# A change to a kernel

A Trainium2 kernel in Tile. Each change is traced through the code before it is run; then its result is given, and at the end why.

## The kernel

This version passes the check below. Parts that the changes do not touch are left out, as marked.

~~~python
import math
from contextlib import ExitStack
import concourse.bass as bass
import concourse.tile as tile
from concourse import mybir
from concourse._compat import with_exitstack
from concourse.bass import ds
from concourse.masks import make_identity
F32 = mybir.dt.float32
I32 = mybir.dt.int32
AF = mybir.ActivationFunctionType
ALU = mybir.AluOpType
AX = mybir.AxisListType
PSUM = bass.MemoryType.PSUM
DRAM = bass.MemoryType.DRAM
P = 128
CH = 56
JB = 7
S, V = 64, 32
F = S + 3 * V
EPS = 1e-5
NEG = -1.0e30
GR = 8
WN = 64
WC = 3
WM = 32
HW = 42
FAR = 1.0e6
R2, R3 = 1.0 / math.sqrt(2.0), 1.0 / math.sqrt(3.0)
def bc(ap, axis, n):
    ap = ap.unsqueeze(axis)
    shape = list(ap.shape)
    shape[axis] = n
    return ap.to_broadcast(shape)
@with_exitstack
def kernel_body(ctx: ExitStack, tc: tile.TileContext, t: dict, out: bass.AP):
    nc = tc.nc
    vec, act, pe, pool = nc.vector, nc.scalar, nc.tensor, nc.gpsimd
    NP = t["x"].shape[0]
    J = NP // P
    NB = J // JB
# ... lines 42 to 49 stand in the diff
    NBLK = -(-(NP + WN) // WN)
    NW0 = -(-NCH // WC)
    NBLK0 = NP // WM
    const = ctx.enter_context(tc.tile_pool(name="const", bufs=1))
    dram = ctx.enter_context(tc.tile_pool(name="dram", bufs=1, space=DRAM))
    ident = const.tile([P, P], F32, name="ident")
    make_identity(nc, ident)
    before = const.tile([P, P], F32, name="before")
# ... lines 58 to 63 left out
        base=0,
# ... lines 65 to 71 left out
    ones = const.tile([P, 1], F32, name="ones")
# ... lines 73 to 77 left out
    def load(pool_, src, rows, cols, name):
        w = pool_.tile([rows, cols], F32, name=name)
        nc.sync.dma_start(w, src)
        return w
# ... lines 82 to 86 left out
    def load_diag(pool_, src, name, scale=1.0):
# ... lines 88 to 92 left out
        if scale != 1.0:
            vec.tensor_scalar(w, w, scale, None, ALU.mult)
        return w
    def load_rows(pool_, src, n, name):
        w = pool_.tile([P, n], F32, name=name)
        nc.sync.dma_start(w, src.rearrange("(o n) -> o n", o=1).to_broadcast([P, n]))
        return w
# ... lines 100 to 112 stand in the diff
    }
    with tc.tile_pool(name="prep", bufs=1) as prep:
        n = NIT * CH
# ... lines 116 to 123 left out
        sh = prep.tile([P, n, 4], F32, name="sh")
# ... lines 125 to 150 left out
        y4 = prep.tile([P, NCH, 4], F32, name="y4")
        vec.tensor_copy(y4, y5[:, :, 0:4])
        with tc.tile_pool(name="prep_ps", bufs=2, space=PSUM) as ps, tc.tile_pool(name="prep_sb", bufs=3) as sb:
            for c in range(0, NCH, 32):
                m = min(32, NCH - c)
                pt = ps.tile([P, P], F32, name="pt")
                pe.transpose(pt[0 : 4 * m, :], y4[:, c : c + m, :].rearrange("p c i -> p (c i)"), ident)
# ... lines 158 to 167 stand in the diff
    win0G = const.tile([WM, NW0], I32, name="win0G")
    win0F = const.tile([P, NW0], F32, name="win0F")
    win0S = const.tile([P, NW0], I32, name="win0S")
    lane0 = const.tile([P, 1], F32, name="lane0")
    head = const.tile([P, 1], F32, name="head")
    with tc.tile_pool(name="win", bufs=1) as sb, tc.tile_pool(name="winp", bufs=1, space=PSUM) as ps:
        ii = sb.tile([P, WN], I32, name="ii")
# ... lines 175 to 182 left out
        d = sb.tile([P, NCH], F32, name="d")
# ... lines 184 to 186 left out
        first = sb.tile([1, NW], F32, name="first")
        vec.tensor_copy(first, d[0:1, :].rearrange("p (w c) -> p w c", c=GR // 2)[:, :, 0])
        pb = ps.tile([P, NW], F32, name="pb")
# ... lines 190 to 196 stand in the diff
            vec.tensor_scalar(winF[q, :], pair[q, :, h], lane[q, :], None, ALU.add)
        vec.tensor_copy(winX, winF)
        r = sb.tile([P, NCH], F32, name="r")
        vec.tensor_sub(
            r.rearrange("p (w c) -> p w c", c=GR // 2), d.rearrange("p (w c) -> p w c", c=GR // 2), bc(base, 2, GR // 2)
        )
        a = sb.tile([P, NCH], F32, name="a")
# ... lines 204 to 213 left out
        pe.matmul(pn, s, ones, start=True, stop=True)
# ... lines 215 to 217 left out
        b0 = sb.tile([1, NW0], F32, name="b0")
# ... lines 219 to 221 left out
        K = tab_n[0]
        vec.memset(hi[0][:, 0:K], -FAR)
        vec.tensor_copy(hi[0][:, K:], b0[:, 0 : NW0 - K])
        step, i = K, 0
# ... lines 226 to 243 left out
        nb = sb.tile([P, NW0], F32, name="nb")
# ... lines 245 to 248 left out
        far = sb.tile([P, NW0], F32, name="far")
# ... lines 250 to 258 left out
        for q in range(WC):
# ... lines 260 to 265 left out
            vec.tensor_scalar(bq, bq, float(WM), None, ALU.is_ge)
            vec.tensor_add(bq, bq, sq)
            vec.tensor_tensor(a[:, q:NCH:WC], bq, bd[:, 0:m], ALU.max)
        vec.tensor_scalar(r, d, float(NP - 1), None, ALU.is_lt)
        vec.tensor_mul(a, a, r)
# ... lines 271 to 276 stand in the diff
            pe.transpose(pt[0:m, :], d[:, c : c + m], ident)
            dt = sb.tile([P, P], F32, name="dt")
            vec.tensor_copy(dt[0:m, :], pt[0:m, :])
            nc.sync.dma_start(late0[c : c + m, :], dt[0:m, :])
        vec.tensor_reduce(s, a, AX.X, ALU.max)
        pe.matmul(pn, s, ones, start=True, stop=True)
        vec.tensor_scalar(n, pn, 1.0, float(NIT), ALU.min, ALU.mult)
# ... lines 284 to 300 left out
        pt = ps.tile([P, 4, P], F32, name="pt", bufs=3)
        pe.transpose(pt[0:S, 0, :], x[:, j, 0:S], ident)
        pe.transpose(pt[0 : 3 * V, 1, :], x[:, j, S:F], ident)
        xt = sb.tile([P, 2, P], F32, name="xt")
# ... lines 305 to 324 left out
        ft = sb.tile([P, 2, JB, F], F32, name="ft")
        for j in range(JB):
            xt = transposed(sb, ps, xn, j)
            po = ps.tile([P, 2, F], F32, name="po")
# ... lines 329 to 334 left out
    def pre(sb, ps, l, w, b, by_node):
# ... lines 336 to 338 left out
        ft = sb.tile([P, JB, F], F32, name="ft1")
        sk = sb.tile([P, JB, 192], F32, name="sk")
        for j in range(JB):
            xt = transposed(sb, ps, x, j)
            po = ps.tile([P, 512], F32, name="po")
# ... lines 344 to 347 left out
            if by_node:
                a = A[:, b * JB + j : b * JB + j + 1]
                vec.tensor_scalar(ft[:, j, :], po[:, 0:F], a, None, ALU.mult)
                vec.tensor_scalar(sk[:, j, 0:sw], po[:, F : F + sw], a, None, ALU.mult)
            else:
                act.copy(ft[:, j, :], po[:, 0:F])
                act.copy(sk[:, j, 0:sw], po[:, F : F + sw])
        s = slice(b * JB, (b + 1) * JB)
        nc.sync.dma_start(node_rows(feat[l + 1][0:NP, :])[:, s, :], ft)
# ... lines 357 to 395 stand in the diff
        tb = tables_of(sb, 0, b).rearrange("p k j (h w) -> p k (j h) w", h=4)
        mx = sb.tile([P, JB * 4], F32, name="mx")
        vec.tensor_reduce(mx, tb[:, :, :, 41].rearrange("p k m -> p m k"), AX.X, ALU.max)
        sc = sb.tile([P, K, JB * 4], F32, name="sc")
        for k in range(K):
            vec.tensor_sub(sc[:, k], tb[:, k, :, 41], mx)
        act.activation(sc, sc, AF.Exp)
# ... lines 403 to 417 left out
            po = ps.tile([P, 512], F32, name="po")
# ... lines 419 to 424 left out
        o, _ = summed(sb, ps, l, w, b)
# ... lines 426 to 456 left out
    def products(sb, f, w, sh, y, tp, G, cross=True):
        fs, fv = f[:, :, 0:S], f[:, :, S:F].rearrange("p g (i c) -> p g i c", i=3)
        vb = tp[:, :, (96 if cross else 97) :].rearrange("p g (i c) -> p g i c", i=3)
        def ws(lo, n):
            return w[:, :, lo : lo + n]
        def wv(lo):
            return bc(w[:, :, lo : lo + V], 2, 3)
        if w is None:
            vec.tensor_mul(tp[:, :, 0:S], fs, y.to_broadcast([P, G, S]))
            vec.tensor_mul(vb[:, :, :, S : S + V], fv, bc(y.to_broadcast([P, G, V]), 2, 3))
            ts = fs
        else:
            u = f
            if y is not None:
                u = sb.tile([P, G, F], F32, name="u_y0", bufs=1)
                vec.tensor_mul(u, f, y.to_broadcast([P, G, F]))
            vec.tensor_mul(tp[:, :, 0:S], u[:, :, 0:S], ws(0, S))
            uv = u[:, :, S:F].rearrange("p g (i c) -> p g i c", i=3)
            vec.tensor_mul(vb[:, :, :, S : S + V], uv, wv(128))
            ts = sb.tile([P, G, S], F32, name="u_ts", bufs=1)
            vec.tensor_mul(ts, fs, ws(S, S))
        vec.tensor_mul(vb[:, :, :, 0:S], bc(ts, 2, 3), bc(sh[:, :, 0:3], 3, S))
        d = sb.tile([P, G, 3, V], F32, name="u_d", bufs=1)
        vec.tensor_mul(d, fv, bc(sh[:, :, 0:3], 3, V))
        vec.tensor_add(d[:, :, 0, :], d[:, :, 0, :], d[:, :, 1, :])
        if w is None:
            vec.tensor_add(tp[:, :, S:96], d[:, :, 0, :], d[:, :, 2, :])
        else:
            vec.tensor_add(d[:, :, 0, :], d[:, :, 0, :], d[:, :, 2, :])
            vec.tensor_mul(tp[:, :, S:96], d[:, :, 0, :], ws(160, V))
        if not cross:
            return
        if w is not None:
            q = sb.tile([P, G, 3, V], F32, name="u_q", bufs=1)
            vec.tensor_mul(q, fv, wv(192))
        else:
            q = fv
        e = sb.tile([P, G, 3, V], F32, name="u_e", bufs=1)
        vec.tensor_mul(d[:, :, 0:2, :], q[:, :, 1:3, :], bc(sh[:, :, 2:4], 3, V))
        vec.tensor_mul(d[:, :, 2, :], q[:, :, 0, :], bc(sh[:, :, 1], 2, V))
        vec.tensor_mul(e[:, :, 0, :], q[:, :, 2, :], bc(sh[:, :, 1], 2, V))
        vec.tensor_mul(e[:, :, 1:3, :], q[:, :, 0:2, :], bc(sh[:, :, 2:4], 3, V))
        vec.tensor_sub(vb[:, :, :, 96:128], d, e)
    def gather(o, table, idx):
        pool.indirect_dma_start(
            out=o,
            out_offset=None,
            in_=table,
            in_offset=bass.IndirectOffsetOnAxis(ap=idx, axis=0),
        )
# ... lines 507 to 512 left out
    def scatter_rows(sb, same, idx_f, scat, g, G):
# ... lines 514 to 516 left out
        vec.tensor_reduce(k, m, AX.X, ALU.add)
        vec.tensor_scalar(k, k, 0.0, None, ALU.is_equal)
        s = slice(g * G, (g + 1) * G)
        r = sb.tile([P, G], F32, name="row", bufs=1)
# ... lines 521 to 614 stand in the diff
        e = sb.tile([P, H * P], F32, name="e", bufs=3)
        for h in range(2):
            nc.sync.dma_start(e[h * S : (h + 1) * S, :], e_at(h))
        same = same_rows(sb, srow, src)
        scat = sb.tile([P, GR], I32, name="scat")
        scatter_rows(sb, same, src, scat, 0, GR)
# ... lines 621 to 629 left out
            on = sb.tile([P, H, 2, WN], F32, name="on")
# ... lines 631 to 633 left out
            pt = ps.tile([P, 512], F32, name="ph", bufs=1)
# ... lines 635 to 637 left out
        ph = ps.tile([P, H * P], F32, name="ph", bufs=1)
        pe.matmul(ph, w["w1"], e, start=True, stop=True)
        hid = sb.tile([P, H * P], F32, name="hid")
# ... lines 641 to 654 left out
        for c in range(GR):
            pa = ps.tile([P, 480], F32, name="pa", bufs=2)
            pe.matmul(pa, same[:, c, :], tp[:, c, :], start=True, stop=True)
            o = sb.tile([P, 480], F32, name="o", bufs=4)
            act.copy(o, pa)
            pool.indirect_dma_start(
                out=tabs[1][(g * GR + c) % K][:, :],
                out_offset=bass.IndirectOffsetOnAxis(ap=scat[:, c : c + 1], axis=0),
                in_=o,
# ... lines 664 to 711 stand in the diff
            ai = sb.tile([P, 1], I32, name="ai")
            vec.tensor_copy(ai, at)
            vec.tensor_scalar(at, at, float(WN), None, ALU.add)
# ... lines 715 to 726 stand in the diff
    def crossed(o, x, n, eng):
        b = x.rearrange("p c i (j k) -> p c (i j) k", k=V)
        for k, (p, q) in enumerate(((7, 5), (2, 6), (3, 1))):
            eng.tensor_tensor(o[:, 0:n, k, 96:P], b[:, 0:n, p, :], b[:, 0:n, q, :], ALU.subtract)
    class Window0:
        def __init__(self, w, sb, ps, n, yr, at, gi, y, rows, ids, node_idx, dst, tps):
            self.w, self.sb, self.ps, self.n = w, sb, ps, n
            self.yr, self.at = yr, at
            self.gi, self.y, self.ids, self.node_idx, self.dst = gi, y, ids, node_idx, dst
            self.rows, self.tps = rows, tps
        def load(self):
            sb, n = self.sb, self.n
            self.f = sb.tile([P, WC, F], F32, name="f", bufs=5)
            self.fw = sb.tile([WM, F], F32, name="fw", bufs=5)
            for c in range(n):
                yield gather(self.f[:, c, :], feat[0][:, :], self.gi[:, c : c + 1])
            gather(self.fw, feat[1][:, :], self.node_idx)
            self.dn = sb.tile([P, WC * P], self.dst.dtype, name="dn", bufs=3)
            nc.sync.dma_start(self.dn[:, 0 : n * P], self.dst.to_broadcast([P, n * P]))
        def masks(self):
            sb, e = self.sb, self.n * P
            self.on = sb.tile([P, WC * P], F32, name="on", bufs=3)
# ... lines 749 to 758 left out
        def weights(self):
            n, w = self.n, self.w
            self.wy = self.ps.tile([P, 4, 512], F32, name="wy", bufs=1)
            half, c0 = self.at
            for c in range(n):
                for i in range(4):
                    q = slice(i * 32, (i + 1) * 32)
                    pe.matmul(
                        self.wy[:, i, c * F : (c + 1) * F],
                        self.yr[q, (c0 + c) * P : (c0 + c + 1) * P],
                        w["rbf"][q, half, :],
                        start=True,
                        stop=True,
                    )
# ... lines 773 to 780 left out
            x = self.sb.tile([P, WC, 3, 3 * V], F32, name="x1", bufs=2)
# ... lines 782 to 792 left out
            x = self.sb.tile([P, WC, 3, 3 * V], F32, name="x2", bufs=2)
# ... lines 794 to 808 left out
            self.xt[c] = self.sb.tile([P, 4, P], F32, name="xt", bufs=3)
# ... lines 810 to 832 left out
            self.sc = sb.tile([P, WC, 4], F32, name="sc", bufs=2)
# ... lines 834 to 865 left out
        def sums(self, c):
            if c == 0:
                self.pa = self.ps.tile([P, 481], F32, name="m", bufs=1)
            pe.matmul(self.pa, self.p[:, c * P : (c + 1) * P], self.m2[:, c, 0:481], start=c == 0, stop=c == self.n - 1)
            if c == self.n - 1:
                self.a = self.sb.tile([P, 481], F32, name="a", bufs=4)
                act.copy(self.a, self.pa)
# ... lines 873 to 902 left out
        def write(self, table):
            pool.indirect_dma_start(
                out=table[:, :],
                out_offset=bass.IndirectOffsetOnAxis(ap=self.rows, axis=0),
                in_=self.row,
                in_offset=None,
            )
# ... lines 910 to 925 left out
    def edge_loop0(w, res):
        with tc.tile_pool(name="sb0", bufs=1) as sb, tc.tile_pool(name="ps0", bufs=1, space=PSUM) as ps:
            def rotating(name, k, first):
                ts = [sb.tile([P, WC, 512], F32, name=f"{name}{i}") for i in range(k)]
                for x in ts:
                    vec.memset(x[:, :, 480:512], 0.0)
                    if first:
                        vec.memset(x[:, :, 480:481], first)
# ... lines 934 to 945 stand in the diff
                    return lambda *_: iter(())
            ws, yr = [], None
            with tc.manual_schedule():
                for s in range(NW0 + 10):
                    def at(lag):
                        return ws[s - lag] if 0 <= s - lag < NW0 else none()
                    new = none()
                    if s < NW0:
                        c0 = s * WC
# ... lines 955 to 1009 left out
        with ExitStack() as c2:
# ... lines 1011 to 1014 left out
            si = io.tile([P, CH], I32, name="si")
# ... lines 1016 to 1026 left out
            gi = sb.tile([WM, 1], I32, name="gi")
            vec.tensor_copy(gi, at_[0:WM, :])
            ri = sb.tile([P, 1], I32, name="ri")
# ... lines 1030 to 1039 left out
            for c0 in range(0, CH, WC):
# ... lines 1041 to 1076 left out
                x.write(tabs[0][0])
    def resident(wp):
        si = wp.tile([P, NIT, CH], I32, name="r_src")
        nc.sync.dma_start(si, t["src_col"].rearrange("(a p) c -> p a c", p=P))
        sf = wp.tile([P, NCH], F32, name="r_srcf")
        vec.tensor_copy(sf, si.rearrange("p a c -> p (a c)"))
        di = wp.tile([P, NIT, CH], I32, name="r_dst")
# ... lines 1084 to 1098 stand in the diff
        vec.tensor_copy(y5[:, :, 4:5], y5[:, :, 0:1])
        return {
            "src": si.rearrange("p a c -> p (a c)"),
            "srcf": sf,
            "rel": rel,
            "y": y5,
        }
# ... lines 1106 to 1113 stand in the diff
                "beta_s": load_rows(wp, t["L0_gnn_beta_s"], S, "beta_s"),
                "s": [load(wp, t["L0_gnn_Ws_src"], S, S, "ws_src"), load(wp, t["L0_gnn_Ws_dst"], S, S, "ws_dst")],
                "v": [load_diag(wp, t["L0_gnn_Wv_src"], "wv_src"), load_diag(wp, t["L0_gnn_Wv_dst"], "wv_dst")],
# ... lines 1117 to 1145 left out
            pt = ps.tile([P, 4, P], F32, name="pt", bufs=3)
# ... lines 1147 to 1149 left out
            po = ps.tile([P, 2, F], F32, name="po")
# ... lines 1151 to 1163 left out
            vec.tensor_scalar(cs[S:96, :], cs[S:96, :], R3, None, ALU.mult)
            vec.tensor_scalar(cv[96:P, :], cv[96:P, :], R2, None, ALU.mult)
            vec.tensor_scalar(ls, ls, cs, 0.5, ALU.mult, ALU.mult)
            vec.tensor_scalar(lv, lv, cv, 0.5, ALU.mult, ALU.mult)
# ... lines 1168 to 1174 stand in the diff
        w1, w2 = {1: ("W_fc1", "W_fc2"), 2: ("Wfc1", "Wfc2"), 3: ("fc_w1", "fc_w2")}[l]
        nin, wn = (16, 192) if l == 2 else (64, 224)
        a = wp.tile([2 * nin, P], F32, name="w1")
        vec.memset(a, 0.0)
        b = wp.tile([P, wn], F32, name="w2")
# ... lines 1180 to 1192 stand in the diff
            os = load_scaled(wp, t[n + "W_out_s"], 96, 96, "os", 1.0 / 32.0)
            ov = load_scaled(wp, t[n + "W_out_v"], P, V, "ov", 1.0 / 32.0)
            return [(0, 96, os, 0, True, True)] + [(96 + i * P, P, ov, 96 + i * V, True, True) for i in range(3)]
# ... lines 1196 to 1199 left out
        rows = 448 if l == 2 else 640
# ... lines 1201 to 1203 left out
        def put(row, src, lo, scale=None):
            m, c = src.shape
            while m:
                k, p = row // P, row % P
                q = min(m, P - p)
                at = big[p : p + q, k, lo : lo + c]
# ... lines 1210 to 1212 left out
                src, row, m = src[q:, :], row + q, m - q
# ... lines 1214 to 1217 left out
        def vectors(row, a, b, i, sign=1.0):
            put(row, wv[a:b, :], vat + i * V, None if sign == 1.0 else sign)
        scalars(0, 0, S)
# ... lines 1221 to 1237 stand in the diff
    def node_weights(wp, l):
        s8, s32 = 0.125, 1.0 / math.sqrt(32.0)
        fs, fv, ks, kv, a, b = {
# ... lines 1241 to 1250 left out
    for l in (1, 2, 3):
        with tc.tile_pool(name=f"w{l}", bufs=1) as wp:
            with tc.tile_pool(name=f"nodes{l}", bufs=2) as sb, tc.tile_pool(
                name=f"nodes{l}p", bufs=2, space=PSUM
            ) as ps:
# ... lines 1256 to 1266 left out
                we = edge_weights(wp, l)
                for b in range(NB):
                    if l == 1:
                        post0(sb, ps, w0, b)
                    elif l == 2:
                        post_gated(sb, ps, 1, wo, b)
# ... lines 1273 to 1279 stand in the diff
        wo = out_weights(wp, 3)
        for b in range(NB):
            post_gated(sb, ps, 3, wo, b)
            s = slice(b * JB, (b + 1) * JB)
# ... lines 1284 to 1303 left out
    def padded(a, rows, value=0):
# ... lines 1305 to 1335 left out
    res = np.empty((n, F), got.dtype)
    res[:, order] = got[:n]
    return res
~~~

## The check

Each version is built for the chip and then run in the instruction-level simulator with its race detector on. The run must end, and the outputs must be finite and agree with the reference within bounds. A version can fail by a data race, a semaphore race, a deadlock, NaN or inf, wrong values, a read of memory that it has not written, or a refusal by the build. The simulator fills memory that was never written with NaN and refuses most reads of bytes that still belong to an earlier tile. Tile gives a tile its slot at its first write; tiles of one tag take their slots in the order in which the code first writes them, while other ready work may be reordered; a deadlock over slots is found when the kernel is built.

## Change 1, to the kernel above

~~~diff
--- before.py
+++ after.py
@@ -42,8 +42,7 @@
     E = t["src_row"].shape[1]
     NIT = E // (P * CH)
     TRASH = NP
-    ZR = -(-(NP + P) // (NIT * P))
-    NROWS = NIT * ZR * P
+    NROWS = NP + P
     NCH = NIT * CH
     NG = NCH // GR
     NW = 2 * NG
@@ -100,13 +99,14 @@
     late = dram.tile([NIT * P, CH], F32, name="late")
     sh_l1 = dram.tile([NIT * P, CH * 4], F32, name="sh_l1")
     late0 = dram.tile([NCH, P], F32, name="late0")
+    late0e = dram.tile([NIT * P, CH], F32, name="late0e")
     y_rows = dram.tile([NCH * 4, P], F32, name="y_rows")
     feat = [dram.tile([NROWS if i in (1, 2) else NP, F], F32, name=f"feat{i}") for i in range(5)]
     skip_w = {1: 192, 2: 160, 3: 192}
     skip = {l: dram.tile([NP, w], F32, name=f"skip{l}") for l, w in skip_w.items()}
     tab_n = {0: 2, 1: 3, 2: 2, 3: 2}
-    tab_w = {0: HW, 1: 480, 2: 449, 3: 640}
-    tab_r = {0: 4 * (NP + P), 1: NROWS, 2: NROWS, 3: NROWS}
+    tab_w = {0: HW, 1: 480, 2: 161, 3: 160}
+    tab_r = {0: 4 * (NP + P), 1: NROWS, 2: 4 * (NP + P), 3: 4 * (NP + P)}
     tabs = {
         l: [dram.tile([tab_r[l], tab_w[l]], F32, name=f"tab{l}_{k}") for k in range(tab_n[l])]
         for l in range(4)
@@ -158,10 +158,11 @@
                 yt = sb.tile([P, P], F32, name="yt")
                 act.copy(yt[0 : 4 * m, :], pt[0 : 4 * m, :])
                 nc.sync.dma_start(y_rows[4 * c : 4 * (c + m), :], yt[0 : 4 * m, :])
-    winS = const.tile([WN, NW], I32, name="winS")
     winX = const.tile([P, NG], I32, name="winX")
     winF = const.tile([P, NG], F32, name="winF")
     iota_n = const.tile([P, WN], F32, name="iota_n")
+    zeros = const.tile([P, 2560], F32, name="zeros")
+    vec.memset(zeros, 0.0)
     lane = const.tile([P, 1], F32, name="lane")
     todo = const.tile([1, 1], I32, name="todo")
     todo0 = const.tile([1, 1], I32, name="todo0")
@@ -190,7 +191,6 @@
         pe.matmul(pb, one, first, start=True, stop=True)
         base = sb.tile([P, NW], F32, name="base")
         vec.tensor_copy(base, pb)
-        vec.tensor_scalar(winS, base[0:WN, :], lane[0:WN, :], None, ALU.add)
         pair = base.rearrange("p (g h) -> p g h", h=2)
         for h in range(2):
             q = slice(h * WN, (h + 1) * WN)
@@ -271,6 +271,7 @@
         vec.tensor_scalar(d, d, FAR, None, ALU.add)
         vec.tensor_mul(d, d, a)
         vec.tensor_scalar(d, d, -FAR, None, ALU.add)
+        nc.sync.dma_start(late0e.rearrange("(a p) c -> p a c", p=P), d.rearrange("p (a c) -> p a c", a=NIT))
         for c in range(0, NCH, P):
             m = min(P, NCH - c)
             pt = ps.tile([P, P], F32, name="pt")
@@ -357,39 +358,48 @@
         nc.sync.dma_start(node_rows(skip[l])[:, s, :], sk[:, :, 0:sw])
     def tables_of(sb, l, b):
         k = tab_n[l]
-        w = tab_w[l] if l else 4 * HW
-        tb = sb.tile([P, k, JB, w], F32, name="tb", bufs=2 if l == 0 else 1)
+        h = 1 if l == 1 else 4
+        tb = sb.tile([P, k, JB, h * tab_w[l]], F32, name="tb", bufs=2 if l == 0 else 1)
         for i in range(k):
-            view = tabs[l][i][0 : NP if l else 4 * NP, :].rearrange("(p j) w -> p j w" if l else "(p j h) w -> p j (h w)", p=P, j=J)
+            view = tabs[l][i][0 : h * NP, :].rearrange("(p j h) w -> p j (h w)", p=P, j=J)
             eng = nc.sync if i % 2 else nc.scalar
             eng.dma_start(tb[:, i], view[:, b * JB : (b + 1) * JB, :])
         return tb
     def summed(sb, ps, l, w, b):
         tb = tables_of(sb, l, b)
-        for i in range(1, tab_n[l]):
-            vec.tensor_add(tb[:, 0], tb[:, 0], tb[:, i])
+        if l == 2:
+            x = sb.tile([P, JB, 449], F32, name="x2")
+            a, c = (tb[:, i].rearrange("p j (h w) -> p j h w", h=4) for i in range(2))
+            vec.tensor_add(x[:, :, 0:160], a[:, :, 0, 0:160], c[:, :, 0, 0:160])
+            vec.tensor_add(x[:, :, 448], a[:, :, 0, 160], c[:, :, 0, 160])
+            q = x[:, :, 160:448].rearrange("p j (h w) -> p j h w", h=3)
+            vec.tensor_add(q, a[:, :, 1:4, 0:96], c[:, :, 1:4, 0:96])
+        else:
+            for i in range(1, tab_n[l]):
+                vec.tensor_add(tb[:, 0], tb[:, 0], tb[:, i])
+            x = tb[:, 0]
         o = sb.tile([P, JB, 192], F32, name="sums")
         for j in range(JB):
             po = ps.tile([P, 512], F32, name="po")
-            xs, n = [], 0
+            xs_, n = [], 0
             for k in range(0, len(w), 4):
                 part = w[k : k + 4]
                 pt = ps.tile([P, 4, P], F32, name="pt", bufs=3)
                 for q, (lo, m, *_) in enumerate(part):
-                    pe.transpose(pt[0:m, q, :], tb[:, 0, j, lo : lo + m], ident)
+                    pe.transpose(pt[0:m, q, :], x[:, j, lo : lo + m], ident)
                 xt = sb.tile([P, 4, P], F32, name=f"st{k}")
                 if all(m == P for _, m, *_ in part):
                     act.copy(xt[:, 0 : len(part), :], pt[:, 0 : len(part), :])
                 else:
                     for q, (lo, m, *_) in enumerate(part):
                         act.copy(xt[0:m, q, :], pt[0:m, q, :])
-                xs += [xt[0:m, q, :] for q, (lo, m, *_) in enumerate(part)]
-            for x, (lo, m, m_w, at, first, last) in zip(xs, w):
+                xs_ += [xt[0:m, q, :] for q, (lo, m, *_) in enumerate(part)]
+            for xt, (lo, m, m_w, at, first, last) in zip(xs_, w):
                 c = m_w.shape[-1]
-                pe.matmul(po[:, at : at + c], x, m_w, start=first, stop=last)
+                pe.matmul(po[:, at : at + c], xt, m_w, start=first, stop=last)
                 n = max(n, at + c)
             vec.tensor_copy(o[:, j, 0:n], po[:, 0:n])
-        return o, tb[:, 0, :, tab_w[l] - 1]
+        return o, x[:, :, 448] if l == 2 else None
     def post0(sb, ps, w, b):
         x = X[:, b * JB : (b + 1) * JB, :]
         K = tab_n[0]
@@ -521,94 +531,199 @@
         vec.tensor_scalar(r, idx_f[:, s], trash, None, ALU.subtract)
         vec.tensor_mul(r, r, k)
         vec.tensor_scalar(scat[:, s], r, trash, None, ALU.add)
-    def blocks(l):
-        if l == 3:
-            return 13 * V, [
-                [(8, 1, 5, 0)],
-                [(1, 1, 3, 160), (6, 1, 2, 256)],
-                [(0, 1, 3, 320), (5, 2, 2, 416)],
-                [(1, 1, 2, 480), (4, 1, 3, 544)],
-            ]
-        return 10 * V, [[(5, 1, 5, 0)], [(1, 1, 3, 160)], [(0, 1, 3, 256)], [(1, 1, 2, 352), (4, 1, 1, 416)]]
-    def group23(l, w, sb, ps, g, gi, rel, y, e_at, sc):
-        K = tab_n[l]
-        wn = 192 if l == 2 else 224
-        nin = w["nin"]
-        H = GR // 2
-        f = sb.tile([P, GR, F], F32, name="f", bufs=3)
-        for c in range(GR):
-            gather(f[:, c, :], feat[l + 1][:, :], gi[:, c : c + 1])
-        e = sb.tile([2 * nin, H * P], F32, name="e", bufs=3)
-        for h in range(2):
-            nc.sync.dma_start(e[h * nin : (h + 1) * nin, :], e_at(h))
-        on = sb.tile([P, GR, WN], F32, name="on")
-        vec.tensor_tensor(on, bc(rel, 2, WN), bc(iota_n, 1, GR), ALU.is_equal)
-        oy = sb.tile([P, GR, 4, WN], F32, name="oy")
-        vec.tensor_mul(oy, bc(on, 2, 4), bc(y, 3, WN))
-        ph = ps.tile([P, H * P], F32, name="ph", bufs=1)
-        pe.matmul(ph, w["w1"], e, start=True, stop=True)
-        hid = sb.tile([P, H * P], F32, name="hid")
-        act.activation(hid, ph, AF.Silu, scale=w["hs"])
-        ww = sb.tile([P, GR, wn], F32, name="ww")
-        for c in range(0, H, 2):
-            pw = [ps.tile([P, 2, wn], F32, name="pw", bufs=3) for h in range(2)]
-            for k in range(2):
-                for h in range(2):
-                    q = slice(h * S, (h + 1) * S)
-                    pe.matmul(pw[h][:, k, :], hid[q, (c + k) * P : (c + k + 1) * P], w["w2"][q, :], start=True, stop=True)
-            for h in range(2):
-                act.copy(ww[:, h * H + c : h * H + c + 2, :], pw[h])
-        n, parts = blocks(l)
-        pr = sb.tile([P, GR, n], F32, name="pr")
-        fs, fv = f[:, :, 0:S], f[:, :, S:F].rearrange("p g (i c) -> p g i c", i=3)
-        pb = pr.rearrange("p g (b c) -> p g b c", c=V)
-        lo = 8 if l == 3 else 5
-        vec.tensor_mul(pr[:, :, lo * V : lo * V + S], fs, ww[:, :, 0:S])
-        vec.tensor_mul(pr[:, :, V : V + S], fs, ww[:, :, S : 2 * S])
-        vec.tensor_mul(pb[:, :, lo + 2 : lo + 5, :], fv, bc(ww[:, :, 128:160], 2, 3))
-        vec.tensor_mul(pb[:, :, 3:5, :], fv[:, :, 0:3:2, :], bc(ww[:, :, 160:192], 2, 2))
-        vec.tensor_mul(pb[:, :, 0, :], fv[:, :, 1, :], ww[:, :, 160:192])
-        if l == 3:
-            vec.tensor_mul(pb[:, :, 5:8, :], fv, bc(ww[:, :, 192:224], 2, 3))
-        nb = 1 if l == 2 else 2
-        pa = ps.tile([P, nb, 512], F32, name="pa", bufs=2)
-        for c in range(H):
-            for i in range(4):
-                for q, (b0, step, m, at) in enumerate(parts[i]):
-                    bank, col = (at // 320, at % 320) if l == 3 else (0, at)
-                    first = c == 0 and q == 0 and (i == 0 or (l == 3 and i == 2))
-                    for h in range(2):
-                        pe.matmul(
-                            pa[h * WN : (h + 1) * WN, bank, col : col + m * V],
-                            oy[:, h * H + c, i, :],
-                            pb[:, h * H + c, b0 : b0 + (m - 1) * step + 1 : step, :],
-                            start=first,
-                            stop=c == H - 1,
-                            skip_group_check=True,
-                        )
+    class Pair23:
+        BLOCKS = {
+            2: (10, [[(5, 1, 5)], [(0, 1, 3)], [(1, 1, 3)], [(1, 1, 2), (4, 1, 1)]]),
+            3: (13, [[(8, 1, 5)], [(2, 1, 5)], [(0, 1, 5)], [(1, 1, 3), (5, 2, 2)]]),
+        }
+        def __init__(self, l, w, sb, ps, ns, gi, rel, y, e_at, rows, prs):
+            self.l, self.w, self.sb, self.ps, self.ns = l, w, sb, ps, ns
+            self.gi, self.rel, self.y, self.e_at, self.rows, self.prs = gi, rel, y, e_at, rows, prs
+            self.n = sum(ns)
+            self.halves = [h for h in range(2) if ns[h]]
+        def load(self):
+            sb, nin = self.sb, self.w["nin"]
+            self.f = sb.tile([P, 2 * WC, F], F32, name="f", bufs=4)
+            self.e = sb.tile([2 * nin, WC * P], F32, name="e", bufs=4)
+            for h in self.halves:
+                nc.sync.dma_start(self.e[h * nin : (h + 1) * nin, 0 : self.ns[h] * P], self.e_at(h))
+            for c in range(self.n):
+                yield gather(self.f[:, c, :], feat[self.l + 1][:, :], self.gi[:, c : c + 1])
+        def hidden(self):
+            w, m = self.w, self.ns[0] * P
+            ph = self.ps.tile([P, 512], F32, name="pp", bufs=2)
+            k = len(self.halves) * w["nin"]
+            pe.matmul(ph[:, 0:m], w["w1"][0:k, :], self.e[0:k, 0:m], start=True, stop=True)
+            self.hid = self.sb.tile([P, WC * P], F32, name="hid", bufs=2)
+            act.activation(self.hid[:, 0:m], ph[:, 0:m], AF.Silu, scale=w["hs"])
+        def weights(self):
+            w, w_z = self.w["w2"], self.w["w2z"]
+            wn = w.shape[-1]
+            self.ww = self.ps.tile([P, 2 * WC, 256], F32, name="ww", bufs=2)
+            for q in (0, WC + 1, 1, WC + 2, 2, WC):
+                h, c = q // WC, q % WC
+                if c < self.ns[h]:
+                    k = slice(0, P) if q in (2, WC) else slice(h * S, (h + 1) * S)
+                    m = w_z[:, h, :] if q in (2, WC) else w[k, :]
+                    pe.matmul(self.ww[:, q, 0:wn], self.hid[k, c * P : (c + 1) * P], m, start=True, stop=True)
+            if self.l == 2:
+                self.wy = self.sb.tile([P, 2 * WC, 96], F32, name="wy", bufs=2)
+                for c in range(self.n):
+                    act.activation(self.wy[:, c, :], self.ww[:, c, 0:96], AF.Copy, scale=self.y[:, c, 0:1])
+        def places(self):
+            n = self.n
+            self.oy = oy = self.sb.tile([P, 2 * WC, P], F32, name="oy", bufs=3)
+            oy4 = oy.rearrange("p c (i m) -> p c i m", i=4)[:, 0:n]
+            eq = (bc(self.rel, 2, WM), bc(iota_n[:, 0:WM], 1, n), ALU.is_equal)
+            if self.l == 2:
+                vec.tensor_tensor(oy4[:, :, 0, :], *eq)
+                vec.tensor_mul(oy4[:, :, 1:4, :], bc(oy4[:, :, 0, :], 2, 3), bc(self.y[:, :, 1:4], 3, WM))
+            else:
+                on = self.sb.tile([P, 2 * WC, WM], F32, name="on", bufs=2)
+                vec.tensor_tensor(on[:, 0:n], *eq)
+                vec.tensor_mul(oy4, bc(on[:, 0:n], 2, 4), bc(self.y, 3, WM))
+        def products(self):
+            l, n = self.l, self.n
+            self.pr = next(self.prs)
+            pr = self.pr[:, 0:n]
+            f, ww = self.f[:, 0:n], self.ww[:, 0:n]
+            fs, fv = f[:, :, 0:S], f[:, :, S:F].rearrange("p g (i c) -> p g i c", i=3)
+            lo = 8 if l == 3 else 5
+            pb = pr[:, :, 0 : (lo + 5) * V].rearrange("p g (b c) -> p g b c", c=V)
+            wy = ww if l == 3 else self.wy[:, 0:n]
+            def pairs(b0, b1, y, w):
+                vec.tensor_mul(pb[:, :, b0 : b1 + 1 : b1 - b0, :], fv[:, :, 0:3:2, :], bc(w, 2, 2))
+                vec.tensor_mul(pb[:, :, y, :], fv[:, :, 1, :], w)
+            vec.tensor_mul(pr[:, :, lo * V : (lo + 2) * V], fs, wy[:, :, 0:S])
+            vec.tensor_mul(pb[:, :, lo + 2 : lo + 5, :], fv, bc(wy[:, :, S:96], 2, 3))
+            if l == 3:
+                vec.tensor_mul(pr[:, :, 2 * V : 4 * V], fs, ww[:, :, 96:160])
+                pairs(6, 7, 0, ww[:, :, 160:192])
+                pairs(1, 4, 5, ww[:, :, 192:224])
+            else:
+                vec.tensor_mul(pr[:, :, V : 3 * V], fs, ww[:, :, 96:160])
+                pairs(0, 4, 3, ww[:, :, 160:192])
+        def sums(self, h):
+            nb, parts = self.BLOCKS[self.l]
+            m = nb * V + (self.l == 2)
+            pa = self.ps.tile([P, 512], F32, name="pp", bufs=2)
+            for c in range(self.ns[h]):
+                q = h * WC + c
+                pe.matmul(pa[:, 0:m], self.oy[:, q, :], self.pr[:, q, 0:m], start=c == 0, stop=c == self.ns[h] - 1)
+            if h == 0:
+                self.o = [None] * 2
+            o = self.o[h] = self.sb.tile([P, tab_w[self.l]], F32, name="o", bufs=8)
+            for i, ps_ in enumerate(parts):
+                q, at = slice(i * WM, (i + 1) * WM), 0
+                for b0, step, k in ps_:
+                    e = k * V + (self.l == 2 and i == 0)
+                    if step == 1:
+                        act.copy(o[q, at : at + e], pa[q, b0 * V : b0 * V + e])
+                    else:
+                        x = pa[q, 0 : nb * V].rearrange("p (b c) -> p b c", c=V)
+                        act.copy(o[q, at : at + e].rearrange("p (b c) -> p b c", c=V), x[:, b0 : b0 + (k - 1) * step + 1 : step, :])
+                    at += k * V
+        def write(self, h, op=ALU.bypass):
+            pool.indirect_dma_start(
+                out=tabs[self.l][h][:, :],
+                out_offset=bass.IndirectOffsetOnAxis(ap=self.rows[h], axis=0),
+                in_=self.o[h],
+                in_offset=None,
+                compute_op=op,
+            )
+    def edge_loop23(l, w, res):
+        ft = {2: "es16T", 3: "ef64T"}[l]
+        def rotating(sb, k):
+            nb = Pair23.BLOCKS[l][0]
+            ts = [sb.tile([P, 2 * WC, nb * V + (l == 2)], F32, name=f"pr{i}") for i in range(k)]
             if l == 2:
-                for h in range(2):
-                    pe.matmul(
-                        pa[h * WN : (h + 1) * WN, 0, 448:449],
-                        on[:, h * H + c, :],
-                        ones,
-                        start=False,
-                        stop=c == H - 1,
-                        skip_group_check=True,
-                    )
-        o = sb.tile([P, tab_w[l]], F32, name="o")
-        if l == 3:
-            act.copy(o.rearrange("p (a b) -> p a b", a=2), pa[:, :, 0:320])
-        else:
-            act.copy(o, pa[:, 0, 0:449])
-        for h in range(2):
-            pool.indirect_dma_start(
-                out=tabs[l][h % K][:, :],
-                out_offset=bass.IndirectOffsetOnAxis(ap=sc[h], axis=0),
-                in_=o[h * WN : (h + 1) * WN, :],
-                in_offset=None,
-                compute_op=ALU.add,
-            )
+                for x in ts:
+                    vec.memset(x[:, :, nb * V : nb * V + 1], 1.0)
+            while True:
+                yield from ts
+        with tc.tile_pool(name=f"sb{l}", bufs=1) as sb, tc.tile_pool(name=f"ps{l}", bufs=1, space=PSUM) as ps:
+            prs = rotating(sb, 3)
+            if l == 2:
+                for i in range(8):
+                    o = sb.tile([P, tab_w[l]], F32, name="o", bufs=8)
+                    vec.memset(o, 0.0)
+            xs = []
+            NPAIR = -(-NW0 // 2)
+            with tc.manual_schedule():
+                for s in range(NPAIR + 4):
+                    if s < NPAIR:
+                        c0 = s * 2 * WC
+                        ns = [max(0, min(WC, NCH - c0 - h * WC)) for h in range(2)]
+                        q = slice(c0, c0 + sum(ns))
+                        def e_at(h, c0=c0, ns=ns):
+                            c = c0 + h * WC
+                            return t[ft][:, c * P : (c + ns[h]) * P]
+                        rows = [win0S[:, 2 * s + h : 2 * s + h + 1] for h in range(2) if ns[h]]
+                        xs.append(Pair23(l, w, sb, ps, ns, res["src"][:, q], res["rel"][:, q], res["y"][:, q, 0:4], e_at, rows, prs))
+                    x0, x1, x2, x3, x4 = (xs[s - k] if 0 <= s - k < NPAIR else None for k in range(5))
+                    load = x0.load() if x0 else iter(())
+                    if x4:
+                        x4.write(0)
+                    for _ in range(3):
+                        next(load, None)
+                    if x2:
+                        x2.places()
+                    if x3:
+                        x3.sums(0)
+                    if x1:
+                        x1.hidden()
+                    if x2:
+                        x2.weights()
+                        x2.products()
+                    if x4 and 1 in x4.halves:
+                        x4.write(1)
+                    for _ in load:
+                        pass
+                    if x3 and 1 in x3.halves:
+                        x3.sums(1)
+        with ExitStack() as c2:
+            n = nc.values_load(todo0[0:1, 0:1], min_val=0, max_val=NIT)
+            it = c2.enter_context(tc.For_i(0, n, 1))
+            io = c2.enter_context(tc.tile_pool(name=f"late{l}", bufs=1))
+            rows = ds(it * P, P)
+            far = io.tile([P, CH], F32, name="far")
+            nc.sync.dma_start(far, late0e[rows, :])
+            si = io.tile([P, CH], I32, name="si")
+            nc.sync.dma_start(si, t["src_col"][rows, :])
+            y = io.tile([P, CH, 4], F32, name="y")
+            nc.sync.dma_start(y, t["ea5"][rows, :].rearrange("p (c i) -> p c i", i=5)[:, :, 0:4])
+            at = io.tile([P, 1], F32, name="at")
+            vec.tensor_copy(at, lane0)
+            c2.enter_context(tc.For_i(0, NBLK0, 1))
+            sb = c2.enter_context(tc.tile_pool(name=f"lsb{l}", bufs=1))
+            ps = c2.enter_context(tc.tile_pool(name=f"lps{l}", bufs=1, space=PSUM))
+            prs = rotating(sb, 1)
+            if l == 2:
+                for i in range(8):
+                    o = sb.tile([P, tab_w[l]], F32, name="o", bufs=8)
+                    vec.memset(o, 0.0)
+            rel = sb.tile([P, CH], F32, name="rel")
+            vec.tensor_scalar(rel, far, at[:, 0:1], None, ALU.subtract)
+            vec.tensor_scalar(rel, rel, lane0, None, ALU.add)
+            ri = sb.tile([P, 1], I32, name="ri")
+            vec.tensor_scalar(ri, at, 4.0, head, ALU.mult, ALU.add)
+            vec.tensor_scalar(at, at, float(WM), None, ALU.add)
+            for c0 in range(0, CH, 2 * WC):
+                ns = [max(0, min(WC, CH - c0 - h * WC)) for h in range(2)]
+                q = slice(c0, c0 + sum(ns))
+                def e_at(h, c0=c0, ns=ns):
+                    return t[ft][:, ds(it * (CH * P) + (c0 + h * WC) * P, ns[h] * P)]
+                x = Pair23(l, w, sb, ps, ns, si[:, q], rel[:, q], y[:, q, :], e_at, [ri, ri], prs)
+                for _ in x.load():
+                    pass
+                x.hidden()
+                x.weights()
+                x.places()
+                x.products()
+                for h in x.halves:
+                    x.sums(h)
+                for h in x.halves:
+                    x.write(h, ALU.add)
     def group1(w, sb, ps, g, dst, rel, sh, e_at, src, srow, sc):
         H = GR // 2
         K = tab_n[1]
@@ -664,48 +779,38 @@
                 in_offset=None,
                 compute_op=ALU.add,
             )
-    def edge_loop(l, w, res):
-        ft = {1: "ef64T", 2: "es16T", 3: "ef64T"}[l]
-        nin = w["nin"]
+    def edge_loop1(w, res):
         H = GR // 2
-        with tc.tile_pool(name=f"sb{l}", bufs=2) as sb, tc.tile_pool(name=f"ps{l}", bufs=2, space=PSUM) as ps:
-            if l == 1:
-                sh = sb.tile([P, NIT, CH * 4], F32, name="r_sh", bufs=1)
-                nc.sync.dma_start(sh, sh_l1.rearrange("(a p) m -> p a m", p=P))
-                sh = sh.rearrange("p a (c i) -> p (a c) i", i=4)
+        with tc.tile_pool(name="sb1", bufs=2) as sb, tc.tile_pool(name="ps1", bufs=2, space=PSUM) as ps:
+            sh = sb.tile([P, NIT, CH * 4], F32, name="r_sh", bufs=1)
+            nc.sync.dma_start(sh, sh_l1.rearrange("(a p) m -> p a m", p=P))
+            sh = sh.rearrange("p a (c i) -> p (a c) i", i=4)
             for g in range(NG):
                 s = slice(g * GR, (g + 1) * GR)
                 def e_at(h, g=g):
-                    return t[ft][:, (g * GR + h * H) * P : (g * GR + (h + 1) * H) * P]
-                if l == 1:
-                    def dst_at(h, g=g):
-                        return t["dst_row"][0:1, (g * GR + h * H) * P : (g * GR + (h + 1) * H) * P]
-                    srow = t["src_row"][0:1, g * GR * P : (g + 1) * GR * P]
-                    group1(w, sb, ps, g, dst_at, None, sh[:, s, :], e_at, res["srcf"][:, s], srow, (winX[:, g : g + 1], winF[:, g : g + 1]))
-                else:
-                    sc = [winS[:, 2 * g + h : 2 * g + h + 1] for h in range(2)]
-                    group23(l, w, sb, ps, g, res["src"][:, s], res["rel"][:, s], res["y"][:, s, 0:4], e_at, sc)
+                    return t["ef64T"][:, (g * GR + h * H) * P : (g * GR + (h + 1) * H) * P]
+                def dst_at(h, g=g):
+                    return t["dst_row"][0:1, (g * GR + h * H) * P : (g * GR + (h + 1) * H) * P]
+                srow = t["src_row"][0:1, g * GR * P : (g + 1) * GR * P]
+                group1(w, sb, ps, g, dst_at, None, sh[:, s, :], e_at, res["srcf"][:, s], srow, (winX[:, g : g + 1], winF[:, g : g + 1]))
         with ExitStack() as c2:
             n = nc.values_load(todo[0:1, 0:1], min_val=0, max_val=NIT)
             it = c2.enter_context(tc.For_i(0, n, 1))
-            io = c2.enter_context(tc.tile_pool(name=f"late{l}", bufs=1))
+            io = c2.enter_context(tc.tile_pool(name="late1", bufs=1))
             rows = ds(it * P, P)
             far = io.tile([P, CH], F32, name="far")
             nc.sync.dma_start(far, late[rows, :])
             si = io.tile([P, CH], I32, name="si")
             nc.sync.dma_start(si, t["src_col"][rows, :])
             y = io.tile([P, CH, 4], F32, name="y")
-            if l == 1:
-                sf = io.tile([P, CH], F32, name="sf")
-                vec.tensor_copy(sf, si)
-                nc.sync.dma_start(y, sh_l1[rows, :].rearrange("p (c i) -> p c i", i=4))
-            else:
-                nc.sync.dma_start(y, t["ea5"][rows, :].rearrange("p (c i) -> p c i", i=5)[:, :, 0:4])
+            sf = io.tile([P, CH], F32, name="sf")
+            vec.tensor_copy(sf, si)
+            nc.sync.dma_start(y, sh_l1[rows, :].rearrange("p (c i) -> p c i", i=4))
             at = io.tile([P, 1], F32, name="at")
             vec.tensor_copy(at, lane)
             c2.enter_context(tc.For_i(0, NBLK, 1))
-            sb = c2.enter_context(tc.tile_pool(name=f"lsb{l}", bufs=1))
-            ps = c2.enter_context(tc.tile_pool(name=f"lps{l}", bufs=2, space=PSUM))
+            sb = c2.enter_context(tc.tile_pool(name="lsb1", bufs=1))
+            ps = c2.enter_context(tc.tile_pool(name="lps1", bufs=2, space=PSUM))
             rel = sb.tile([P, CH], F32, name="rel")
             vec.tensor_scalar(rel, far, at[:, 0:1], None, ALU.subtract)
             vec.tensor_scalar(rel, rel, lane, None, ALU.add)
@@ -715,12 +820,9 @@
             for g in range(CH // GR):
                 s = slice(g * GR, (g + 1) * GR)
                 def e_at(h, g=g):
-                    return t[ft][:, ds(it * (CH * P) + (g * GR + h * H) * P, H * P)]
-                if l == 1:
-                    srow = t["src_row"][0:1, ds(it * (CH * P) + g * GR * P, GR * P)]
-                    group1(w, sb, ps, g, None, rel[:, s], y[:, s, :], e_at, sf[:, s], srow, (ai,))
-                else:
-                    group23(l, w, sb, ps, g, si[:, s], rel[:, s], y[:, s, :], e_at, [ai[0:WN, :]] * 2)
+                    return t["ef64T"][:, ds(it * (CH * P) + (g * GR + h * H) * P, H * P)]
+                srow = t["src_row"][0:1, ds(it * (CH * P) + g * GR * P, GR * P)]
+                group1(w, sb, ps, g, None, rel[:, s], y[:, s, :], e_at, sf[:, s], srow, (ai,))
     def dotted(o, x, n):
         b = x.rearrange("p c i (j k) -> p c (i j) k", k=V)
         vec.tensor_reduce(o[:, 0:n, 3, S:96], b[:, 0:n, 0:9:4, :].rearrange("p c b k -> p c k b"), AX.X, ALU.add)
@@ -934,12 +1036,16 @@
                 while True:
                     yield from ts
             tps = (rotating("tp", 2, 0.0), rotating("m2", 3, 1.0))
-            fills = [(l, k, r) for r in range(0, NROWS // P, ZR) for l in range(1, 4) for k in range(tab_n[l])]
+            ZC = zeros.shape[-1]
+            fills = [
+                (l, k, c) for l in range(1, 4) for k in range(tab_n[l]) for c in range(0, tab_r[l] // P * tab_w[l], ZC)
+            ]
             def fill():
                 if fills:
-                    l, k, r = fills.pop(0)
-                    view = tabs[l][k].rearrange("(p r) w -> p r w", p=P)
-                    nc.sync.dma_start(view[:, r : r + ZR, :], w["zeros"][:, :, 0 : tab_w[l]])
+                    l, k, c = fills.pop(0)
+                    view = tabs[l][k].rearrange("(p r) w -> p (r w)", p=P)
+                    m = min(ZC, view.shape[1] - c)
+                    nc.sync.dma_start(view[:, c : c + m], zeros[:, 0:m])
             class none:
                 n = 0
                 def __getattr__(self, name):
@@ -1084,15 +1190,16 @@
         nc.sync.dma_start(di, t["dst_col"].rearrange("(a p) c -> p a c", p=P))
         rel = wp.tile([P, NCH], F32, name="r_rel")
         vec.tensor_copy(rel, di.rearrange("p a c -> p (a c)"))
-        r = rel.rearrange("p (g h c) -> p g h c", h=2, c=GR // 2)
-        fi = wp.tile([1, NW], F32, name="r_first")
-        vec.tensor_copy(fi, rel[0:1, :].rearrange("p (w c) -> p w c", c=GR // 2)[:, :, 0])
+        fi = wp.tile([1, NW0], F32, name="r_first")
+        vec.tensor_copy(fi, rel[0:1, 0:NCH:WC])
         one = wp.tile([1, P], F32, name="r_one")
         vec.memset(one, 1.0)
         with tc.tile_pool(name="r_ps", bufs=1, space=PSUM) as ps:
-            pb = ps.tile([P, NW], F32, name="r_pb")
+            pb = ps.tile([P, NW0], F32, name="r_pb")
             pe.matmul(pb, one, fi, start=True, stop=True)
-            vec.tensor_sub(r, r, bc(pb.rearrange("p (g h) -> p g h", h=2), 3, GR // 2))
+            for q in range(WC):
+                r = rel[:, q:NCH:WC]
+                vec.tensor_sub(r, r, pb[:, 0 : r.shape[-1]])
         y = wp.tile([P, NIT, CH * 5], F32, name="r_y")
         nc.sync.dma_start(y, t["ea5"].rearrange("(a p) m -> p a m", p=P))
         y5 = y.rearrange("p a (c i) -> p (a c) i", i=5)
@@ -1106,8 +1213,6 @@
     res = resident(ctx.enter_context(tc.tile_pool(name="resident", bufs=1)))
     with ExitStack() as c0:
         wp = c0.enter_context(tc.tile_pool(name="w0", bufs=1))
-        zeros = wp.tile([P, ZR, 640], F32, name="zeros")
-        vec.memset(zeros, 0.0)
         with tc.tile_pool(name="nodes0", bufs=2) as sb, tc.tile_pool(name="nodes0p", bufs=2, space=PSUM) as ps:
             w = {
                 "gamma_s": load_rows(wp, t["L0_gnn_gamma_s"], S, "gamma_s"),
@@ -1168,7 +1273,6 @@
             adot = wp.tile([P, S], F32, name="adot")
             nc.sync.dma_start(adot, t["L0_gnn_alpha_dot"].rearrange("o h a -> o (h a)").to_broadcast([P, S]))
             we = {"rbf": rbf, "ms": ms, "mv": load(wp, t["L0_gnn_Wv_val"], P, V, "w_mv"), "ls": ls, "lv": lv, "adot": adot}
-        we["zeros"] = zeros
         edge_loop0(we, res)
     def edge_weights(wp, l):
         n = f"L{l}_gnn_"
@@ -1180,13 +1284,24 @@
         for h in range(2):
             q = slice(h * S, (h + 1) * S)
             nc.sync.dma_start(a[h * nin : (h + 1) * nin, q], t[n + w1])
-            nc.sync.dma_start(b[q, :], t[n + w2])
+            if l == 1:
+                nc.sync.dma_start(b[q, :], t[n + w2])
+            else:
+                for to, lo, m in ((0, 0, S), (S, 128, V), (96, S, S), (160, 160, wn - 160)):
+                    nc.sync.dma_start(b[q, to : to + m], t[n + w2][:, lo : lo + m])
         if l != 1:
             vec.tensor_scalar(b, b, 0.125, None, ALU.mult)
         vec.tensor_scalar(b[:, 160:192], b[:, 160:192], R3, None, ALU.mult)
         if l != 2:
             vec.tensor_scalar(b[:, 192:224], b[:, 192:224], R2, None, ALU.mult)
-        return {"w1": a, "w2": b, "nin": nin, "hs": {1: 1.0, 2: 0.25, 3: 0.125}[l]}
+        bz = None
+        if l != 1:
+            bz = wp.tile([P, 2, wn], F32, name="w2z")
+            vec.memset(bz, 0.0)
+            for h in range(2):
+                q = slice(h * S, (h + 1) * S)
+                vec.tensor_copy(bz[q, h, :], b[q, :])
+        return {"w1": a, "w2": b, "w2z": bz, "nin": nin, "hs": {1: 1.0, 2: 0.25, 3: 0.125}[l]}
     def out_weights(wp, l):
         n = f"L{l}_gnn_"
         if l == 1:
@@ -1221,17 +1336,18 @@
         for i in range(3):
             vectors(S + i * V, S, 96, i)
         if l == 2:
-            for i, (s_, d_) in enumerate(((160, 224), (288, 256), (352, 416))):
+            for i, (s_, d_) in enumerate(((192, 160), (256, 320), (352, 416))):
                 vectors(s_, 0, S, i)
                 scalars(d_, S, 96)
             vec.tensor_scalar(big, big, r, None, ALU.mult)
         else:
-            for i, (s_, d_, c_) in enumerate(((160, 224, 256), (352, 320, 416), (480, 544, 576))):
+            for i, (s_, d_, c_) in enumerate(
+                ((160, 288, {1: 256, 2: 224}), (384, 320, {0: 352, 2: 448}), (512, 608, {0: 480, 1: 576}))
+            ):
                 vectors(s_, 0, S, i)
                 scalars(d_, S, 96)
-                for j in sorted({0, 1, 2} - {i}):
-                    vectors(c_, 96, P, 3 - i - j, -1.0 if (j - i) % 3 == 1 else 1.0)
-                    c_ += V
+                for j, at in c_.items():
+                    vectors(at, 96, P, 3 - i - j, -1.0 if (j - i) % 3 == 1 else 1.0)
             vec.tensor_scalar(big[:, :, 0:96], big[:, :, 0:96], 0.25 / math.sqrt(96.0), None, ALU.mult)
             vec.tensor_scalar(big[:, :, 96:192], big[:, :, 96:192], 0.25 / math.sqrt(128.0), None, ALU.mult)
         return [(k * P, min(P, rows - k * P), big[0 : min(P, rows - k * P), k, :], 0, k == 0, k == nk - 1) for k in range(nk)]
@@ -1273,7 +1389,7 @@
                     else:
                         post2(sb, ps, wo, b)
                     pre(sb, ps, l, w, b, l != 1)
-            edge_loop(l, we, res)
+            edge_loop1(we, res) if l == 1 else edge_loop23(l, we, res)
     with tc.tile_pool(name="w4", bufs=1) as wp, tc.tile_pool(name="nodes4", bufs=2) as sb, tc.tile_pool(
         name="nodes4p", bufs=2, space=PSUM
     ) as ps:
~~~

### Trace

1. The hunks, in order.
- `ZR` goes; `NROWS = NP + P`.
- DRAM `late0e`; tables 2 and 3 get widths 161 and 160, rows `4 * (NP + P)`.
- `winS` goes; `zeros` [P, 2560] moves to `const`.
- The write of `winS` goes.
- DMA of `d` into `late0e`.
- `tables_of` views all tables as `(p j h) w`; `summed` packs l = 2 into `x2`.
- `blocks`, `group23` become `Pair23`, `edge_loop23`: PSUM tags `pp` (bufs 2) and `ww` (bufs 2); SBUF `f`, `e`, `hid`, `wy`, `oy`, `on`, `o`, `pr0..2`.
- `edge_loop` becomes `edge_loop1` (two hunks).
- `fills` in column pieces of 2560.
- `rel` relative to windows of `WC` chunks; `r_pb` [P, NW0].
- `wp`'s `zeros` and `we["zeros"]` go.
- `edge_weights` permutes `b`, adds `bz`.
- `out_weights` offsets.
- The dispatch by `l`.

2. PSUM space in `ps{l}`. `pp` is [P, 512] fp32, 2 KiB, one bank, two slots: 2 banks. `ww` is [P, 6, 256] fp32, 6144 bytes, three banks, two slots: 6 banks. The total is 8, exactly the bank count, and `lps{l}` opens after `ps{l}` closes with the same sum. The node pools close before the dispatch line. It fits with nothing spare.

3. Banks inside `ww`. Chunk q starts at q·1024 bytes, so chunks (0,1), (2,3), (4,5) share banks 0, 1, 2. Each output, 192 or 224 columns, stays inside its bank. Do two row tiles write one bank? The Trainium skill, "PSUM — Partial Sum Buffer", states that TensorE writes from different row tiles into one bank and quadrant collide. Order `(0, 4, 1, 5, 2, 3)`: q = 0, 1 use rows 0:64 and bank 0; q = 4, 5 use rows 64:128 and bank 2; q = 2, 3 use `slice(0, P)` with `w_z` and bank 1. Each bank sees one row tile. Every matmul has `start=True, stop=True`, so cleared bits harm nothing.

4. Readers of `ww`, l = 2. ScalarE copies `ww[:, c, 0:96]` into `wy`; VectorE reads `ww[:, :, 96:160]` and `160:192` of the same banks. Same-bank pairs of two engines within one tile are serialised by Tile. Each `tensor_mul` in `products` has one PSUM input at most (`ww`; `f` and `wy` are SBUF). Legal.

5. Partial pairs. `NCH = 56·NIT`; in the late loop CH = 56 gives c0 = 54, `ns = [2, 0]`, n = 2. `hidden` uses k = nin and m = 256; `w1[0:nin, 64:128]` is zero from `memset(a, 0.0)`, so all of `hid[:, 0:256]` is written. `weights` runs q = 0, 1 only. For NCH mod 6 = 4, `ns = [3, 1]`: `e[nin:2nin, 128:384]` is not loaded by this pair yet is read by `self.e[0:k, 0:m]` with m = 384. That needs NIT ≡ 2 mod 3; NIT comes from input shapes that are not printed. NIT ≡ 1 gives [2, 0], NIT ≡ 0 gives full pairs.

6. Slot rotation in the manual schedule. `f` is written at s, last read by `products` at s+2: 3 live, bufs 4. `e`: s to s+1. `oy`: s+2 to s+3, bufs 3. `pr`: three tiles, written s+2, read s+3. `o`: written s+3, read s+4, bufs 8. `pp` order per step is `sums(0)`, `hidden`, `sums(1)`, each read at once by ScalarE. No cycle appears.

7. Who writes all of `o`? For l = 3, each of the four parts totals 5 blocks: (8,1,5), (2,1,5), (0,1,5), (1,1,3)+(5,2,2). All 160 columns of all four quadrants are written. For l = 2, `o` is [P, 161]. Part 0: k = 5, e = 161, columns 0:161 of partitions 0:32. Part 1: (0,1,3), columns 0:96 of 32:64. Part 2: 0:96 of 64:96. Part 3: (1,1,2) then (4,1,1), columns 0:64 and 64:96 of 96:128. Columns 96:161 of partitions 32:128 are never written in this tile.

8. The read. `write` passes `in_=self.o[h]`, the whole [128, 161] tile, to `indirect_dma_start`. What covers the gap? The only candidate is
`o = sb.tile([P, tab_w[l]], F32, name="o", bufs=8)` with `vec.memset(o, 0.0)`, eight times. Those are eight separate tiles of tag `o`, each taking a slot at its memset and released with no reader. `sums` makes a new tile, `self.o[h] = self.sb.tile(..., name="o", bufs=8)`, which reuses one of those slots. By hand: s = 3, `xs[0].sums(0)` writes the ninth tile of the tag; s = 4, `x4.write(0)` reads it whole. Bytes 384..643 of partitions 32..127 still belong to the memset tile. The simulator refuses such a read. Contrast `rotating`: it yields the same `pr{i}` objects that were memset, so `pr[:, :, 320]` is owned by its reader. No such reuse exists for `o`. The fault is met on the first write at l = 2, on every schedule and for any NIT.

9. Earlier changed code, before l = 2. `late0e` is read from `d` after its last update and before the transposes, ordered by tile dependencies. `tables_of` with h = 1 for l = 1: the pattern `(p j h) w` with p and j given infers h = 1 on `NP` rows. `fills`: `tab_r // P * tab_w` equals the view width since `NP + P` divides by 128; `m = min(ZC, ...)` trims the tail. The calls of `fill()` stand in lines left out, so whether the list is drained is not visible. `r_pb` needs NW0 ≤ 512; `rel[:, q:NCH:WC]` has at most NW0 columns. `bz` copies keep partitions aligned at 0 and 64.

10. Later places. `write(0)` for successive windows uses `ALU.bypass` into `tabs[l][0]` at `win0S` rows; whether rows of neighbouring windows overlap depends on lines left out. `summed` for l = 2 reads only `0:161` of h = 0 and `0:96` of h = 1..3, so values would not depend on the gap; x has 160 + 288 + 1 = 449 columns, matching `rows = 448`. The late loop repeats the eight memsets and the same gap.

11. Weighing. PSUM fits exactly and the row-tile rule holds, so the printed lines show no refusal. The unwritten `e` read is possible only for some NIT, and would also be a stale read, arising at the last pair. The read of `o` columns 96:161 on partitions 32:128 is certain and comes at s = 4 of the l = 2 edge loop. The forecast is a refused read of bytes that still belong to an earlier tile.

Verdict before the run: it reads memory that it has not written, or goes out of bounds (chance of passing: 7 in 100).

### Result

The version read memory that it had not written, or went out of bounds.

~~~text
RuntimeError: Attempt to read data for sbuf tensor o_63848 (id: 9603) accessed memory that's potentially conflicting with
  - o_63708 (line 648, id: 9579)
~~~

## Trying a fix

Step 8 found it: `o_63848` is the tile that `sums` makes, `o_63708` one of the eight zeroed tiles whose slot it reuses. Zeroing must belong to the tile read. Eight lasting tiles supply that. Step 5's `e` gap for `ns = [3, 1]` is zeroed too.

~~~diff
--- before.py
+++ after.py
@@ -546,4 +546,6 @@
             self.f = sb.tile([P, 2 * WC, F], F32, name="f", bufs=4)
             self.e = sb.tile([2 * nin, WC * P], F32, name="e", bufs=4)
+            if 0 < self.ns[1] < self.ns[0]:
+                vec.memset(self.e, 0.0)
             for h in self.halves:
                 nc.sync.dma_start(self.e[h * nin : (h + 1) * nin, 0 : self.ns[h] * P], self.e_at(h))
@@ -585,5 +587,5 @@
         def products(self):
             l, n = self.l, self.n
-            self.pr = next(self.prs)
+            self.pr = next(self.prs[0])
             pr = self.pr[:, 0:n]
             f, ww = self.f[:, 0:n], self.ww[:, 0:n]
@@ -613,5 +615,7 @@
             if h == 0:
                 self.o = [None] * 2
-            o = self.o[h] = self.sb.tile([P, tab_w[self.l]], F32, name="o", bufs=8)
+            outs = self.prs[1]
+            o = self.o[h] = outs.pop(0)
+            outs.append(o)
             for i, ps_ in enumerate(parts):
                 q, at = slice(i * WM, (i + 1) * WM), 0
@@ -643,8 +647,8 @@
                 yield from ts
         with tc.tile_pool(name=f"sb{l}", bufs=1) as sb, tc.tile_pool(name=f"ps{l}", bufs=1, space=PSUM) as ps:
-            prs = rotating(sb, 3)
+            outs = [sb.tile([P, tab_w[l]], F32, name=f"o{i}") for i in range(8)]
+            prs = (rotating(sb, 3), outs)
             if l == 2:
-                for i in range(8):
-                    o = sb.tile([P, tab_w[l]], F32, name="o", bufs=8)
+                for o in outs:
                     vec.memset(o, 0.0)
             xs = []
@@ -698,8 +702,8 @@
             sb = c2.enter_context(tc.tile_pool(name=f"lsb{l}", bufs=1))
             ps = c2.enter_context(tc.tile_pool(name=f"lps{l}", bufs=1, space=PSUM))
-            prs = rotating(sb, 1)
+            outs = [sb.tile([P, tab_w[l]], F32, name=f"o{i}") for i in range(8)]
+            prs = (rotating(sb, 1), outs)
             if l == 2:
-                for i in range(8):
-                    o = sb.tile([P, tab_w[l]], F32, name="o", bufs=8)
+                for o in outs:
                     vec.memset(o, 0.0)
             rel = sb.tile([P, CH], F32, name="rel")
~~~

The eight tiles keep their zeros in columns 96:161 of partitions 32:128, since `sums` never writes there, and the scatter reads the same objects. Tile still orders a rewrite after the earlier scatter. Eight tags of one slot take the space of one tag of eight, and PSUM is unchanged. The main risk is a fault behind the first: undrained `fills`, repeated rows under `ALU.bypass`, or a wrong offset. Passing is more likely than not. Chance of passing: 70 in 100.

The patched version passed the check.

The run confirms that lasting `o{i}` tiles remove the refused read: the scatter reads the object that was zeroed. It does not prove the `e` memset, which no run tested alone and which acts only where a pair has `ns = [3, 1]`; there the loads of `e` must wait for it. No part of the change is given up, and the late loop is mended alike. The patched version was not run on a chip.

## Why change 1 failed

The rule comes from the check: most reads of bytes left in a tile's slot by an earlier tile are refused, whatever value they hold. Before the change `group23` filled the whole tile, with `act.copy(o, pa[:, 0, 0:449])` at l = 2, so the scatter found no gap.

By the code, only the checker objects: `summed` reads columns `0:96` alone for h = 1..3, so the gap never reaches a result (not run on a chip). The `o{i}` part of the patch therefore satisfies the check's rule on which tile owns the bytes, and does not change what `summed` computes.

The trace in hindsight. Step 8 decided it, with the gap counted in step 7; both hold. It set the memset tiles apart from the tile made in `sums`.

The first result settles that the build accepts the eight PSUM banks of step 2 and finds no slot cycle in step 6. The pass of the patched version shows no fault left behind what the patch mends for the check's inputs, so the worries of steps 9 and 10 about `fill()`, `r_pb` and the rows of `win0S` did not come true there, though the lines they rest on stay left out. Step 5's read of unloaded `e` for `ns = [3, 1]` remains undecided: NIT is not printed, and the patched version zeroes `e` in that case.

To carry over. When a tile is written in part and then read whole, as by a DMA, check that the rest is covered by some write, such as a memset, to that same tile object, or that the read leaves it out. Zeroing earlier tiles of the same tag leaves the bytes with those tiles.
